# A change to a kernel

A Trainium2 kernel in raw Bass for eight cores. Each change is traced through the code before it is run; then its result is given, and at the end why.

## The inputs

From the reference program:

~~~python
kernel_name = 'mk_xattn_seq_d2_seqx_r8_12c2cf'
~~~

The reference program's inputs, by name, type and shape, before any split over the cores:

~~~text
x: float32 [8, 256, 256]
ctx_2048: float32 [8, 64, 256]
mask_BxS2_ik0: int32 [8, 64]
L0_xattn_ln1_scale: float32 [256]
L0_xattn_ln1_offset: float32 [256]
L0_xattn_wq1: float32 [256, 2048]
L0_xattn_bq1: float32 [2048]
L0_xattn_wk1: float32 [256, 2048]
L0_xattn_bk1: float32 [2048]
L0_xattn_wv1: float32 [256, 2048]
L0_xattn_bv1: float32 [2048]
L0_xattn_wo1: float32 [2048, 256]
L0_xattn_bo1: float32 [256]
L0_xattn_bias_k1: float32 [1, 1, 16, 128]
L0_xattn_bias_v1: float32 [1, 1, 16, 128]
L0_xattn_ln2_scale: float32 [256]
L0_xattn_ln2_offset: float32 [256]
L0_xattn_wq2: float32 [256, 2048]
L0_xattn_bq2: float32 [2048]
L0_xattn_wk2: float32 [256, 2048]
L0_xattn_bk2: float32 [2048]
L0_xattn_wv2: float32 [256, 2048]
L0_xattn_bv2: float32 [2048]
L0_xattn_wo2: float32 [2048, 256]
L0_xattn_bo2: float32 [256]
L0_xattn_bias_k2: float32 [1, 1, 16, 128]
L0_xattn_bias_v2: float32 [1, 1, 16, 128]
L0_xattn_ln_mlp_scale: float32 [256]
L0_xattn_ln_mlp_offset: float32 [256]
L0_xattn_w_fc1: float32 [256, 1024]
L0_xattn_b_fc1: float32 [1024]
L0_xattn_w_fc2: float32 [1024, 256]
L0_xattn_b_fc2: float32 [256]
L1_xattn_q_w: float32 [256, 256]
L1_xattn_q_b: float32 [256]
L1_xattn_kv_w: float32 [256, 512]
L1_xattn_kv_b: float32 [512]
L1_xattn_out_w: float32 [256, 256]
L1_xattn_out_b: float32 [256]
L1_xattn_postnorm_w: float32 [256]
L1_xattn_mlp_w1: float32 [256, 1024]
L1_xattn_mlp_b1: float32 [1024]
L1_xattn_mlp_w2: float32 [1024, 256]
L1_xattn_mlp_b2: float32 [256]
~~~

## The kernel

This version passes the check below. Parts that the changes do not touch are left out, as marked.

~~~python
from contextlib import ExitStack
from concourse import mybir
F32 = mybir.dt.float32
F32R = mybir.dt.float32r
BF16 = mybir.dt.bfloat16
I32 = mybir.dt.int32
ALU = mybir.AluOpType
ACT = mybir.ActivationFunctionType
AX = mybir.AxisListType
P = 128
B, Q, T, D = 8, 256, 64, 256
H, K = 16, 128
LAYERS = 2
DC = D // P
QT = Q // P
T1 = T + 1
GH = 4
NG = H // GH
G = LAYERS * NG
GW = GH * DC * P
KINDS = ("k", "v", "q", "o")
SLOTS = 4
GC = GH * T1
PAIRS = GH // 2
F = 4 * D
FC = F // P
H1, DH = 16, 16
HH = H1 // DC
PAIRS_1 = H1 // 2
PM = PAIRS_1 // DC
N1 = Q + T
LAT_1 = (0, N1 + T)
NR = Q + 2 * T
NORMS = 4
LN_EPS, RMS_EPS = 1e-5, 1e-6
MASKED = -1e30
PRODUCTS = [(0, 0), (0, 1), (1, 0)]
PAIR_ROWS = 2 * DH
ROWS = len(PRODUCTS) * PAIR_ROWS
ROW_MASK = ROWS
ROW_MAX = ROWS + 1
SINGLE = slice(ROWS, P)
KV, FOLD, LOG, VWB, TURN, AV = 0, 1, 3, 5, 6, 7
FC1, FC2 = 1, (0, 6)
CB = 5
QB, KB, VB = (7, 6), (0, 1), 4
LATB = (4, 5)
QS = (4, 6)
KS = ((2, 6), (4, 6))
MAXB, SECOND, CTXB, OUTB = 0, 4, 6, 7
TURN_MAX = (2, 3)
TURN_PV, TURN_ATTN = 2, 3
OUTB_LAST, YB, FREE = 1, (0, 7), 5
WARM_BANK = (KV, FREE)
TURNS = [("kv", 0), ("h", 0), ("kv", 1), ("kv", 2), ("p", 0), ("kv", 3), ("p", 1), ("kv", 4), ("p", 2), ("p", 3), ("kv", 5),
         ("h", 1), ("kv", 6), ("p", 4), ("p", 5), ("p", 7), ("h", 2)]
FC1_PASSES = [(0, 0), (1, 0), (0, 1)]
AHEAD, EARLY = 4, 2
LAG = 3
VALUES_BETWEEN = {5: (0, 0), 6: (0, 2), 7: (1, 0)}
VALUES_AFTER = {5: (0, 1), 7: (1, 1)}
WARM_UP = 10
WARM_NORM, WARM_TURN = (5, 8), 5
CONSTS = {}
_at = 0
for _name, _width in (("bk", LAYERS * H), ("bv", LAYERS * H), ("biask", LAYERS * H), ("biasv", LAYERS * H),
                      ("bq", LAYERS * H), ("norm", NORMS * 2 * DC), ("b1", 2 * FC), ("qb", DC), ("kb", DC), ("head", 2)):
    CONSTS[_name] = (_at, _at + _width)
    _at += _width
NCONST = _at
ROWS_BC = ("b2_0", "b2_1", "vb", "ob")
L1W = ("q", "k", "v", "o")
def build_program(nc, a, out):
    with ExitStack() as ctx:
        def sb(name, shape, dt=F32, c=ctx):
            return c.enter_context(nc.sbuf_tensor(name, shape, dt))
        sems = {}
        def sem(name):
            if name not in sems:
                sems[name] = ctx.enter_context(nc.semaphore(name))
            return sems[name]
        def wait(eng, name, value):
            if value > 0:
                eng.wait_ge(sem(name), value)
        ps = ctx.enter_context(nc.psum_tensor("ps", [P, 8, 512], F32))
        x_sb = sb("x_sb", [P, QT, D])
        ctxT = sb("ctxT", [P, DC, T])
        ident = sb("ident", [P, P])
        ones = sb("ones", [P, P])
        mhalf = sb("mhalf", [P, 1])
# ... lines 91 to 96 left out
        meansq = sb("meansq", [P, QT, 1])
        z_sb = sb("z_sb", [P, QT, D])
        hT = sb("hT", [P, DC, Q])
        hT_hi = sb("hT_hi", [P, DC, Q], F32R)
        hT_lo = sb("hT_lo", [P, DC, Q], F32R)
        ones_r = sb("ones_r", [P, P], F32R)
        warm = sb("warm", [P, 512], BF16)
        warm_act = sb("warm_act", [P, 1])
        mask_i = sb("mask_i", [P, T], I32)
        mask_f = sb("mask_f", [P, T])
        mask_g = sb("mask_g", [P, T])
        l1w = sb("l1w", [P, len(L1W), DC, D])
        mlp0 = ExitStack()
        w_hi0 = sb("w_hi0", [P, 2 * FC * D], F32R, c=mlp0)
        w_lo0 = sb("w_lo0", [P, 2 * FC * D], F32R, c=mlp0)
        mlp0.close()
        q_all = sb("q_all", [P, DC, Q])
        q_hi = sb("q_hi", [P, DC, Q], F32R)
        q_lo = sb("q_lo", [P, DC, Q], F32R)
        latT = sb("latT", [P, DC, Q])
        k_all = sb("k_all", [P, DC, Q])
        k_hi = sb("k_hi", [P, DC, NR], F32R)
        k_lo = sb("k_lo", [P, DC, NR], F32R)
        vlat = sb("vlat", [P, QT, H1, 2, DH])
        mx1 = sb("mx1", [P, QT, PAIRS_1, P - ROWS])
        attn = sb("attn", [P, DC, QT, P])
        aT = sb("aT", [P, DC, Q])
        squares = sb("squares", [P, QT, D])
        out_sb = sb("out_sb", [P, QT, D])
        ring_s = ExitStack()
        ring_0 = sb("ring_0", [P, len(KINDS), GW], c=ring_s)
        ring_s.close()
        Qst = sb("Qst", [P, PAIRS_1, Q], F32R)
        stacker = sb("stacker", [P, 4, PM, P], F32R)
        ring_1 = sb("ring_1", [P, len(KINDS), GW])
        ring_2x = ExitStack()
        ring_2 = sb("ring_2", [P, len(KINDS), GW], c=ring_2x)
        ring_3 = sb("ring_3", [P, len(KINDS), GW], c=ring_2x)
        ring_2x.close()
        w_hi1 = sb("w_hi1", [P, 2 * FC * D], F32R)
        w_lo1 = sb("w_lo1", [P, 2 * FC * D], F32R)
        ring = (ring_0, ring_1, ring_2, ring_3)
        part1 = ExitStack()
        bvd = sb("bvd", [P, LAYERS * H], c=part1)
        kT = sb("kT", [P, LAYERS * H, T1], c=part1)
        vT = sb("vT", [P, LAYERS * H, T], c=part1)
        kv_raw = sb("kv_raw", [P, 2, 2 * GH * T], c=part1)
        bqk = sb("bqk", [P, 2, GC], c=part1)
        bqk_hi = sb("bqk_hi", [P, NG, GC], F32R, c=part1)
# ... lines 146 to 160 left out
        part2 = ExitStack()
        xb = sb("xb", [P, QT, D], c=part2)
        lat = sb("lat", [P, QT, D], c=part2)
        hidden = ExitStack()
        gT = sb("gT", [P, FC, Q], c=hidden)
        gT_hi = sb("gT_hi", [P, FC, Q], F32R, c=hidden)
        gT_lo = sb("gT_lo", [P, FC, Q], F32R, c=hidden)
        hidden.close()
        plat = sb("plat", [P, 2, 2, 2 * QT + 1, Q], c=part2)
        pv_raw = sb("pv_raw", [P, NG, Q], c=part2)
        Kst = sb("Kst", [P, PAIRS_1, 2, N1], F32R, c=part2)
        single = sb("single", [P, 2, N1], c=part2)
        vctx = sb("vctx", [P, H1, 2, DH], c=part2)
        kctx = sb("kctx", [P, DC, T], c=part2)
        rsum = sb("rsum", [P, DC, QT, HH], c=part2)
        part2.close()
        block = ctx.enter_context(nc.Block())
        def out_bank(g):
            return OUTB if g < NG - 1 else OUTB_LAST
        def heads_at(e):
            return slice((1 - e) * T, (1 - e) * T + N1)
        def const(name, lo=0, hi=None):
            first, end = CONSTS[name]
            return consts[:, first + lo:(end if hi is None else first + hi)]
        def heads_of(g):
            return slice(g * GH, (g + 1) * GH)
        def wring(g, kind):
            return ring[g % SLOTS][:, KINDS.index(kind), :]
        def kv_bank(g):
            return TURN if g < G - 1 else KV
        def p_bank(g):
            return KV if g == G - 2 else TURN
        def w_of(g, kind, h, c, lo=0, hi=P):
            at = (h * DC + c) * P
            return wring(g, kind)[:, at + lo:at + hi]
        def w_in(eng, g, kind):
            eng.wait_ge(sem(f"w{kind}_in{g % SLOTS}"), 16 * (g // SLOTS + 1))
        w_full = [ring[n][:].rearrange("p k w -> p (k w)") for n in range(2)]
        w_hi = [w_hi0[:], w_hi1[:]]
        w_lo = [w_lo0[:], w_lo1[:]]
        def fc1_w(w, m, f):
            return w[:, m * F + f * P:m * F + (f + 1) * P]
        def fc2_w(w, f):
            return w[:, DC * F + f * D:DC * F + (f + 1) * D]
        W_PART = tuple(slice(i * FC * D // 2, (i + 1) * FC * D // 2) for i in range(4))
        W_HALF = (slice(0, DC * F), slice(DC * F, DC * F + FC * D))
        x_dram = a["x"].rearrange("(t p) d -> p t d", p=P)
        out_dram = out.rearrange("(t p) d -> p t d", p=P)
        def by_head(t):
            return t.rearrange("p t (h k) -> p t h k", k=T1)
        log_banks = ps[:, LOG:LOG + QT, 0:GC]
        fold_banks = ps[:, FOLD:FOLD + DC, 0:GC]
        @block.sync
        def _(sp):
            def group_loads(g, kinds):
                used = {"k": "kv_mm", "v": "kv_mm", "q": "kfold_mm", "o": "vfold_mm"}
                for kind in kinds:
                    wait(sp, used[kind], g - SLOTS + 1)
                    if kind == "o":
                        wait(sp, "bvw_done", g - SLOTS + 1)
                    sp.dma_start(wring(g, kind), a["wgroups"][g, KINDS.index(kind)]
                                 ).then_inc(sem(f"w{kind}_in{g % SLOTS}"), 16)
# ... lines 223 to 235 left out
            def mlp_loads(n):
                sp.wait_ge(sem("kfold_mm"), SLOTS + n + 1)
                sp.wait_ge(sem("bvw_done"), SLOTS + n + 1)
                sp.wait_ge(sem("vfold_mm"), SLOTS + n + 1)
                for half in range(2):
                    sp.dma_start(w_full[n][:, W_HALF[half]], a["wmlp"][n][:, W_HALF[half]]
                                 ).then_inc(sem(f"mlpw_in{n}{half}"), 16)
            mlp_loads(0)
            sp.dma_start(l1w[:].rearrange("p a c n -> p (a c n)"), a["l1w"]).then_inc(sem("l1w_in"), 16)
            for i in range(len(ROWS_BC)):
                sp.dma_start(rows_bc[:, i, :], a["rows"][i:i + 1, :].partition_broadcast(P)).then_inc(sem("rows_in"), 16)
            mlp_loads(1)
            for qt in range(QT):
                sp.wait_ge(sem("out_made"), qt + 1)
                sp.dma_start(out_dram[:, qt, :], out_sb[:, qt, :]).then_inc(sem("out_done"), 16)
            sp.wait_ge(sem("out_done"), 16 * QT)
        @block.gpsimd
        def _(pool):
            nc.gpsimd.memset(warm[:], 1.0).then_inc(sem("warm_done"), 1)
            nc.gpsimd.memset(ident[:], 0.0).then_inc(sem("ident_zero"), 1)
            nc.gpsimd.memset(rowc[:], 0.0).then_inc(sem("rowc_zero"), 1)
            nc.gpsimd.memset(ones_r[:].bitcast(F32), 1.0)
            nc.gpsimd.memset(mhalf[:], -0.5)
            nc.gpsimd.memset(ones[:], 1.0).then_inc(sem("pool_const"), 1)
            pool.wait_ge(sem("ident_zero"), 1)
            nc.gpsimd.affine_select(out=ident[:], in_=ident[:], compare_op=ALU.not_equal, fill=1.0, base=0,
                                    pattern=[[-1, P]], channel_multiplier=1).then_inc(sem("ident_done"), 1)
            pool.wait_ge(sem("const_in"), 16)
            nc.gpsimd.tensor_copy(kT[:, :, T], const("biask")).then_inc(sem("bias_cols"), 1)
            def root(n):
                pool.wait_ge(sem("vareps_done"), n + 1)
                nc.gpsimd.tensor_tensor(rstd[:], vareps[:], mhalf[:].unsqueeze(1).broadcast_to([P, QT, 1]), ALU.pow
                                        ).then_inc(sem("rstd_done"), 1)
            def low_weights(n, halves):
                for half in halves:
                    pool.wait_ge(sem("w_hi_done"), 4 * n + 2 * half + 2)
                    wait(pool, f"w_lo_done{n}", half)
                    nc.gpsimd.tensor_tensor(w_lo[n][:, W_HALF[half]], w_full[n][:, W_HALF[half]],
                                            w_hi[n][:, W_HALF[half]].bitcast(F32), ALU.subtract
                                            ).then_inc(sem(f"w_lo_done{n}"), 1)
            def query_bias(g):
                pool.wait_ge(sem("kT_done"), g + 1)
                pool.wait_ge(sem("bias_cols"), 1)
                wait(pool, "bqkl_done", g - 1)
                nc.gpsimd.tensor_tensor(bqk[:, g % 2].rearrange("p (h t) -> p h t", t=T1), kT[:, heads_of(g), :],
                                        const("bq", g * GH, (g + 1) * GH).unsqueeze(2).broadcast_to([P, GH, T1]), ALU.mult
                                        ).then_inc(sem("bqk_done"), 1)
                pool.wait_ge(sem("bqkh_done"), g + 1)
                nc.gpsimd.tensor_tensor(bqk_lo[:, g % NG], bqk[:, g % 2], bqk_hi[:, g % NG].bitcast(F32), ALU.subtract
                                        ).then_inc(sem("bqkl_done"), 1)
            def row_constant(g):
                w_in(pool, g, "o")
                wait(pool, "rowc_done", GH * g)
                nc.gpsimd.tensor_tensor(bvw[:], wring(g, "o").rearrange("p (h d) -> p h d", d=D),
                                        const("biasv", g * GH, (g + 1) * GH).unsqueeze(2).broadcast_to([P, GH, D]), ALU.mult
                                        ).then_inc(sem("bvw_done"), 1)
                pool.wait_ge(sem("bvw_done"), g + 1)
                for h in range(GH):
                    wait(pool, "rowc_done", GH * g + h)
                    nc.gpsimd.tensor_tensor(rowc[:, g // NG], rowc[:, g // NG], bvw[:, h], ALU.add
                                            ).then_inc(sem("rowc_done"), 1)
            pool.wait_ge(sem("pool_const"), 1)
# ... lines 298 to 311 left out
            for e in range(2):
                wait(pool, "single_rows", e)
                nc.gpsimd.tensor_copy(single[SINGLE, e, :], ident[SINGLE, ROW_MAX + e:ROW_MAX + e + 1].broadcast_to([P - ROWS, N1])
                                      ).then_inc(sem("single_rows"), 1)
            pool.wait_ge(sem("mask_done"), 1)
            pool.wait_ge(sem("single_rows"), 2)
            row = slice(ROW_MASK, ROW_MASK + 1)
            nc.gpsimd.tensor_copy(single[row].rearrange("p e n -> p (e n)")[:, Q:Q + 2 * T].rearrange("p (e t) -> p e t", t=T),
                                  mask_g[row].unsqueeze(1).broadcast_to([1, 2, T])
                                  ).then_inc(sem("single_rows"), 1)
            pool.wait_ge(sem("single_rows"), 3)
            nc.gpsimd.memset(vctx[:], 0.0).then_inc(sem("vctx_ones"), 1)
            pool.wait_ge(sem("vctx_ones"), 1)
            for e in range(2):
                nc.gpsimd.memset(vctx[e * T:(e + 1) * T, e::2, 1, :], 1.0).then_inc(sem("vctx_ones"), 1)
            pool.wait_ge(sem("vctx_ones"), 3)
            pool.wait_ge(sem("w_lo_v_done"), 2)
            nc.gpsimd.memset(stacker[:].bitcast(F32), 0.0).then_inc(sem("stacker_done"), 1)
            pool.wait_ge(sem("stacker_done"), 1)
            for j, halves in enumerate(PRODUCTS):
                for side, half in enumerate(halves):
                    nc.gpsimd.tensor_copy(stacker[:, 2 * side + half, :, j * PAIR_ROWS:(j + 1) * PAIR_ROWS],
                                          ident[:].rearrange("p (i r) -> p i r", r=PAIR_ROWS)).then_inc(sem("stacker_done"), 1)
            pool.wait_ge(sem("fc2_mm"), QT)
            nc.gpsimd.memset(mx1[:], 0.0).then_inc(sem("mx_zero"), 1)
            pool.wait_ge(sem("mx_zero"), 1)
            nc.gpsimd.memset(mx1[:, :, :, 0:1], -1.0).then_inc(sem("mx_zero"), 1)
            pool.wait_ge(sem("mx_zero"), 2)
            nc.gpsimd.memset(vlat[:, :, :, 1, :], 1.0).then_inc(sem("vlat_ones"), 1)
            pool.wait_ge(sem("vlat_ones"), 1)
            for m in range(DC):
                nc.gpsimd.tensor_copy(Qst[SINGLE, m * PM:(m + 1) * PM, :].rearrange("p i q -> p (i q)"),
                                      ident[SINGLE, ROW_MASK:ROW_MASK + 1].broadcast_to([P - ROWS, PM * Q])
                                      ).then_inc(sem("q_single"), 1)
                pool.wait_ge(sem("q_single"), m + 1)
                if m == 0:
                    for full, high, low, name in ((k_all[:, 1, :], k_hi[:, 1, T:T + Q], k_lo[:, 1, T:T + Q], "k"),
                                                  (q_all[:, 1, :], q_hi[:, 1, :], q_lo[:, 1, :], "q")):
                        pool.wait_ge(sem(f"{name}_all"), DC)
                        nc.gpsimd.tensor_copy(high, full).then_inc(sem(f"{name}1_hi"), 1)
                        pool.wait_ge(sem(f"{name}1_hi"), 1)
                        nc.gpsimd.tensor_tensor(low, full, high.bitcast(F32), ALU.subtract).then_inc(sem(f"{name}1_lo"), 1)
                        pool.wait_ge(sem(f"{name}1_lo"), 1)
            low_weights(1, (0, 1))
            root(3)
        @block.tensor
        def _(pe):
            def mm(o, w, r, start=True, stop=True, **k):
                return pe.matmul(o, w, r, start=start, stop=stop, **k)
            def turn_bank_free(kind, i):
                at = TURNS.index((kind, i))
                if at:
                    before, n = TURNS[at - 1]
                    name, each = {"h": ("hT_done", DC), "kv": ("vT_done", 1), "p": ("ptl_done", 1)}[before]
                    pe.wait_ge(sem(name), each * (n + 1))
            def A(g):
                wait(pe, "kvraw_done", g)
                for n, kind in enumerate("kv"):
                    w_in(pe, g, kind)
                    w = wring(g, kind).rearrange("p (i e c k) -> p i e c k", i=PAIRS, e=2, c=DC)
                    for c in range(DC):
                        for e in range(2):
                            ins = mm(ps[T * e:T * e + T, KV, n * GH * T:(n + 1) * GH * T].rearrange("p (i k) -> p i k", k=K),
                                     ctxT[:, c, :], w[:, :, e, c, :], c == 0, c == DC - 1)
                ins.then_inc(sem("kv_mm"), 1)
            def Tkv(g):
                pe.wait_ge(sem("kvraw_done"), g + 1)
                if kv_bank(g) == TURN:
                    turn_bank_free("kv", g)
                for i in range(2 * PAIRS):
                    ins = pe.transpose(ps[:, kv_bank(g), i * P:(i + 1) * P], kv_raw[:, g % 2, i * P:(i + 1) * P], ident[:])
                ins.then_inc(sem("kvt_mm"), 1)
            def Bk(g):
                w_in(pe, g, "q")
                pe.wait_ge(sem("kT_done"), g + 1)
                wait(pe, "wkl_done", g)
                for h in range(GH):
                    for m in range(DC):
                        ins = mm(ps[:, FOLD + m, h * T1:(h + 1) * T1], w_of(g, "q", h, m), kT[:, g * GH + h, :])
                ins.then_inc(sem("kfold_mm"), 1)
            def C(g):
                w_in(pe, g, "o")
                pe.wait_ge(sem("vT_done"), g + 1)
                wait(pe, "vwl_done", g)
                for j in range(PAIRS):
                    for e in range(2):
                        h = 2 * j + e
                        ins = mm(ps[T * e:T * e + T, VWB, j * D:(j + 1) * D], vT[:, g * GH + h, :],
                                 wring(g, "o")[:, h * D:(h + 1) * D])
                ins.then_inc(sem("vfold_mm"), 1)
            def E(g):
# ... lines 403 to 406 left out
                for qt in range(QT):
                    rows = slice(qt * P, (qt + 1) * P)
                    for n, w in enumerate((WK_hi, WK_lo)):
                        for m in range(DC):
                            mm(ps[:, LOG + qt, 0:GC], hT_hi[:, m, rows], w[:, g % NG, m, :], n == 0 and m == 0, False)
                    for b in (bqk_hi, bqk_lo):
                        mm(ps[:, LOG + qt, 0:GC], ones_r[:], b[:, g % NG, :], False, False)
                    pe.wait_ge(sem("hTl_done"), DC * (g // NG + 1))
                    for m in range(DC):
                        ins = mm(ps[:, LOG + qt, 0:GC], hT_lo[:, m, rows], WK_hi[:, g % NG, m, :], False, m == DC - 1)
                ins.then_inc(sem("logit_mm"), 1)
            def Ft(g):
                pe.wait_ge(sem("pn_done"), g + 1)
                if p_bank(g) == TURN:
                    turn_bank_free("p", g)
                else:
                    pe.wait_ge(sem("vT_done"), G)
                for j in range(PAIRS):
                    for qt in range(QT):
                        ins = pe.transpose(ps[:, p_bank(g), j * Q + qt * P:j * Q + (qt + 1) * P],
                                           pn[:, g % 2, qt, j * P:(j + 1) * P], ident[:])
                ins.then_inc(sem("p_mm"), 1)
            def Gv(g):
                pe.wait_ge(sem("ptl_done"), g + 1)
                pe.wait_ge(sem("vwl_done"), g + 1)
                if g == NG:
                    pe.wait_ge(sem("z_done"), 2 * QT)
                for qt in range(QT):
                    rows = slice(qt * P, (qt + 1) * P)
                    for j in range(PAIRS):
                        for n, (p, w) in enumerate(((pT_hi, VW_hi), (pT_lo, VW_hi), (pT_hi, VW_lo))):
                            ins = mm(ps[:, AV, qt * D:(qt + 1) * D], p[:, g % 2, j, rows], w[:, g % NG, j, :],
                                     False, g % NG == NG - 1 and (j, n) == (PAIRS - 1, 2), skip_group_check=True)
                ins.then_inc(sem("av_mm"), 1)
            def X():
                pe.wait_ge(sem("x_in"), 16)
                for qt in range(QT):
                    mm(ps[:, AV, qt * D:(qt + 1) * D], ident[:], x_sb[:, qt, :], qt == 0, False, skip_group_check=True)
            def R(layer):
                pe.wait_ge(sem("rowc_done"), GH * NG * (layer + 1))
                for qt in range(QT):
                    mm(ps[:, AV, qt * D:(qt + 1) * D], ones[:], rowc[:, layer], False, False, skip_group_check=True)
            def turn_norm(n):
                if n < NORMS - 1:
                    turn_bank_free("h", n)
                else:
                    pe.wait_ge(sem("pctx_done"), PAIRS_1)
                for qt in range(QT):
                    pe.wait_ge(sem("z_done"), QT * n + qt + 1)
                    for m in range(DC):
                        ins = pe.transpose(ps[:, TURN, m * Q + qt * P:m * Q + (qt + 1) * P], z_sb[:, qt, m * P:(m + 1) * P],
                                           ident[:])
                ins.then_inc(sem("h_mm"), 1)
            def keep_warm(count, bank):
                for _ in range(count):
                    mm(ps[:, bank, :], warm[:, 0:P], warm[:])
# ... lines 463 to 478 left out
            def mlp(n):
# ... lines 480 to 497 left out
                def fc2(f):
# ... lines 499 to 505 left out
                    for qt in range(QT):
                        rows = slice(qt * P, (qt + 1) * P)
                        for j, (g, w) in enumerate(((gT_hi, w_hi), (gT_lo, w_hi), (gT_hi, w_lo))):
                            ins = mm(ps[:, FC2[qt], 0:D], g[:, f, rows], fc2_w(w[n], f), f == 0 and j == 0,
                                     f == FC - 1 and j == 2)
                        if f == FC - 1:
# ... lines 512 to 523 left out
            def context():
                pe.wait_ge(sem("l1w_in"), 16)
                pe.wait_ge(sem("vwl_done"), G)
                for m in range(DC):
                    for c in range(DC):
                        mm(ps[:, CB, m * T:(m + 1) * T], kw[:, c, m * P:(m + 1) * P], ctxT[:, c, :], c == 0, c == DC - 1)
                for e in range(2):
                    for c in range(DC):
                        ins = mm(ps[e * T:(e + 1) * T, CB, DC * T:DC * T + D], ctxT[:, c, :], vw[:, c, :], c == 0, c == DC - 1)
                ins.then_inc(sem("vc_mm"), 1)
            context()
# ... lines 535 to 537 left out
            for u in range(QT):
                pe.wait_ge(sem("lat_done"), u + 1)
                for m in range(DC):
                    ins = pe.transpose(ps[:, LATB[m], u * P:(u + 1) * P], lat[:, u, m * P:(m + 1) * P], ident[:])
                    if u == QT - 1:
                        ins.then_inc(sem("lat_t_mm"), 1)
            pe.wait_ge(sem("latT_done"), DC)
            for m in range(DC):
                for bank, w, made in ((KB[m], kw, "kk_mm"), (QB[m], qw, "q_mm")):
                    for c in range(DC):
                        ins = mm(ps[:, bank, 0:Q], w[:, c, m * P:(m + 1) * P], latT[:, c, :], c == 0, c == DC - 1)
                    ins.then_inc(sem(made), 1)
            def stack_q(m):
                pe.wait_ge(sem(f"q{m}_lo"), 1)
                if m:
                    pe.wait_ge(sem("kst_a_done"), 2)
                for i in range(PM):
                    for n, part in enumerate((q_hi, q_lo)):
                        ins = mm(ps[:, QS[m] + i // 2, (i % 2) * Q:(i % 2 + 1) * Q], stacker[:, n, i, :], part[:, m, :], n == 0, n == 1)
                    if i % 2:
                        ins.then_inc(sem("qs_mm"), 1)
            def stack_k(m, half):
                pe.wait_ge(sem(f"k{m}_lo"), 1)
                pe.wait_ge(sem("kc_lo"), DC)
                pe.wait_ge(sem("stacker_done"), 1 + 2 * len(PRODUCTS))
                if m == 0:
                    wait(pe, "q_all", DC * half)
                else:
                    pe.wait_ge(sem("qst_done"), 2 * (1 + half))
                    pe.wait_ge(sem("vl_done"), 1)
                for b in range(2):
                    for n, part in enumerate((k_hi, k_lo)):
                        ins = mm(ps[:, KS[m][half] + b, 0:NR], stacker[:, 2 + n, 2 * half + b, :], part[:, m, :], n == 0, n == 1)
                ins.then_inc(sem("ks_mm"), 1)
            stack_k(0, 0); stack_q(0); stack_k(0, 1)
            def latent_values(u):
                if u == 0:
                    pe.wait_ge(sem("qst_done"), 1)
                for c in range(DC):
                    ins = mm(ps[:, VB, u * D:(u + 1) * D], latT[:, c, u * P:(u + 1) * P], vw[:, c, :], c == 0, c == DC - 1)
                if u == QT - 1:
                    ins.then_inc(sem("vl_mm"), 1)
            def first(n):
                i, qt = divmod(n, QT)
                if n == 0:
                    pe.wait_ge(sem("kconst_done"), PAIRS_1)
                    pe.wait_ge(sem("q_single"), 1)
                    pe.wait_ge(sem("qst_done"), 1)
                    pe.wait_ge(sem("k_all"), DC)
                if n in (0, QT):
                    pe.wait_ge(sem("kst_d_done"), 2 * i + 2)
                if n == 2 * QT:
                    pe.wait_ge(sem("qst_done"), 2)
                    pe.wait_ge(sem("kst_a_done"), 2)
                if n == QT * PM:
                    pe.wait_ge(sem("q_single"), DC)
                    pe.wait_ge(sem("qst_done"), 2 * DC)
                    pe.wait_ge(sem("kst_a_done"), 6)
                wait(pe, "mx_done", n - 1)
                for e in range(2):
                    ins = mm(ps[:, MAXB + 2 * (n % 2) + e, 0:N1], Qst[:, i, qt * P:(qt + 1) * P], Kst[:, i, e, :])
                ins.then_inc(sem("max_mm"), 1)
            def turn_max(i):
                pe.wait_ge(sem("mx_done"), QT * (i + 1))
                for qt in range(QT):
                    ins = mm(ps[SINGLE, TURN_MAX[qt], N1:N1 + P], mx1[:, qt, i, :], ident[:])
                ins.then_inc(sem("mxt_mm"), 1)
            def second(i):
                pe.wait_ge(sem("qmax_done"), i + 1)
                if i == 0:
                    pe.wait_ge(sem("kst_a_done"), 6)
                keys = Kst[:, i].rearrange("p e n -> p (e n)")
                for e in range(2):
                    if i:
                        pe.wait_ge(sem("plat_done"), 2 * i - 1 + e)
                    for c in range(QT):
                        ins = mm(ps[:, SECOND + e, c * Q:(c + 1) * Q], keys[:, LAT_1[e] + c * P:LAT_1[e] + (c + 1) * P], Qst[:, i, :])
                    ins.then_inc(sem("lat_mm"), 1)
                wait(pe, "pctx_done", i)
                mm(ps[:, CTXB, 0:Q], keys[:, Q:Q + 2 * T], Qst[:, i, :]).then_inc(sem("ctxp_mm"), 1)
            def values(g, blocks=range(QT + 1), heads=range(GH)):
                if blocks[0] == 0:
                    pe.wait_ge(sem("plat_done"), 2 * (2 * g + heads[-1] // 2 + 1))
                    pe.wait_ge(sem("pctx_done"), 2 * g + heads[-1] // 2 + 1)
                    if out_bank(g) == OUTB:
                        wait(pe, "raw_done", g)
                    if g == 0:
                        pe.wait_ge(sem("vl_done"), 1)
                        pe.wait_ge(sem("vc_done"), 2)
                for c in blocks:
                    for i in heads:
                        s, e = divmod(i, 2)
                        v = vlat[:, c, GH * g + i] if c < QT else vctx[:, GH * g + i]
                        p = plat[:, g % 2, s, 2 * e + c if c < QT else 2 * QT, :]
                        ins = mm(ps[32 * i:32 * i + 32, out_bank(g), 0:Q], v.rearrange("p r d -> p (r d)"), p, c == 0, c == QT)
                if blocks[-1] == QT and heads[-1] == GH - 1:
                    ins.then_inc(sem("o_mm"), 1)
            def turn_values(m):
                pe.wait_ge(sem("raw_done"), 2 * m + 2)
                pe.wait_ge(sem("qmax_done"), PAIRS_1)
                wait(pe, "attn_done", m)
                for u in range(QT):
                    for g in range(2):
                        ins = pe.transpose(ps[:, TURN_PV, u * D + g * P:u * D + (g + 1) * P],
                                           pv_raw[:, 2 * m + g, u * P:(u + 1) * P], ident[:])
                ins.then_inc(sem("pv_turned"), 1)
            def turn_attn(m):
                pe.wait_ge(sem("attn_done"), m + 1)
                wait(pe, "aT_done", m)
                for u in range(QT):
                    ins = pe.transpose(ps[:, TURN_ATTN, u * P:(u + 1) * P], attn[:, m, u, :], ident[:])
                ins.then_inc(sem("attn_turned"), 1)
            first(0); latent_values(0)
            pe.wait_ge(sem("kst_d_done"), 4)
            first(1); latent_values(1)
            first(2); stack_q(1); turn_max(0); first(3)
            stack_k(1, 0); stack_k(1, 1)
            for i in range(2, PAIRS_1):
                first(2 * i)
                if i > LAG:
                    second(i - LAG)
                if i in VALUES_BETWEEN:
                    group, part = VALUES_BETWEEN[i]
                    values(group, (part,))
                turn_max(i - 1); first(2 * i + 1)
                if i == LAG:
                    second(0)
                if i in VALUES_AFTER:
                    group, part = VALUES_AFTER[i]
                    values(group, (part,))
            second(PAIRS_1 - 3)
            turn_max(PAIRS_1 - 1)
            values(1, (2,))
            second(PAIRS_1 - 2)
            values(2, (0,))
            turn_values(0)
            second(PAIRS_1 - 1)
            values(2, (1, 2))
            def residual_rows(u):
                pe.wait_ge(sem("xb_done"), 2)
                if u == 0:
                    pe.wait_ge(sem("mx_done"), QT * PAIRS_1)
                else:
                    pe.wait_ge(sem("raw_done"), NG - 1)
                mm(ps[:, YB[u], 0:D], ident[:], xb[:, u, :], True, False)
            def out_rows(c):
                pe.wait_ge(sem("aT_done"), c + 1)
                for u in range(QT):
                    ins = mm(ps[:, YB[u], 0:D], aT[:, c, u * P:(u + 1) * P], ow[:, c, :], False, c == DC - 1)
                    if c == DC - 1:
                        ins.then_inc(sem("y_mm"), 1)
            values(NG - 1, heads=(0, 1))
            turn_attn(0)
            values(NG - 1, heads=(2, 3))
            residual_rows(0)
            turn_values(1)
            residual_rows(1)
            out_rows(0)
            turn_attn(1)
            out_rows(1)
            mlp(1)
        @block.scalar
        def _(act):
            A_ = nc.scalar.activation
            def wk_hi(g):
                act.wait_ge(sem("kfold_mm"), g + 1)
                wait(act, "logit_mm", g - NG + 1)
                A_(WK_hi[:, g % NG], fold_banks, ACT.Copy).then_inc(sem("wkh_done"), 1)
            def kv_out(g):
                act.wait_ge(sem("kv_mm"), g + 1)
                wait(act, "kvt_mm", g - 1)
                A_(kv_raw[:, g % 2], ps[:, KV, :], ACT.Copy).then_inc(sem("kvraw_done"), 1)
            def bqk_high(g):
                act.wait_ge(sem("bqk_done"), g + 1)
                wait(act, "logit_mm", g - NG + 1)
                A_(bqk_hi[:, g % NG], bqk[:, g % 2], ACT.Copy).then_inc(sem("bqkh_done"), 1)
            def vw_hi(g):
                act.wait_ge(sem("vfold_mm"), g + 1)
                wait(act, "av_mm", g - NG + 1)
                A_(VW_hi[:, g % NG].rearrange("p j d -> p (j d)"), ps[:, VWB, :], ACT.Copy).then_inc(sem("vwh_done"), 1)
            def exp(g):
                act.wait_ge(sem("sub_done"), g + 1)
                A_(p_sb[:, g % 2], p_sb[:, g % 2], ACT.Exp, scale=float(K) ** -0.5).then_inc(sem("exp_done"), 1)
            def pt_hi(g):
                act.wait_ge(sem("p_mm"), g + 1)
                wait(act, "av_mm", g - 1)
                A_(pT_hi[:, g % 2].rearrange("p j q -> p (j q)"), ps[:, p_bank(g), :], ACT.Copy).then_inc(sem("pth_done"), 1)
            def turned_norm(n):
                act.wait_ge(sem("h_mm"), n + 1)
                first = CONSTS["norm"][0] + n * 2 * DC
                for m in range(DC):
                    ins = A_(hT[:, m, :], ps[:, TURN, m * Q:(m + 1) * Q], ACT.Identity,
                             scale=consts[:, first + m:first + m + 1], bias=consts[:, first + DC + m:first + DC + m + 1])
                    ins.then_inc(sem("hT_done"), 1)
            def w_high(n, part):
                act.wait_ge(sem(f"mlpw_in{n}{part // 2}"), 16)
                A_(w_hi[n][:, W_PART[part]], w_full[n][:, W_PART[part]], ACT.Copy).then_inc(sem("w_hi_done"), 1)
            act.wait_ge(sem("pool_const"), 1)
            A_(warm_act[:], ones[:, 0:1], ACT.Exp)
# ... lines 737 to 746 left out
            act.wait_ge(sem("bvw_done"), G)
            for part in range(len(W_PART)):
                w_high(1, part)
            def mlp(n, func):
                turned_norm(LAYERS + n)
# ... lines 752 to 759 left out
                for f in range(FC):
# ... lines 761 to 763 left out
                    if n == 0:
                        act.wait_ge(sem("single_rows"), 3)
                        A_(Kst[SINGLE, f], single[SINGLE], ACT.Copy).then_inc(sem("kconst_done"), 1)
            act.wait_ge(sem("av_mm"), G)
            act.wait_ge(sem("vareps_done"), LAYERS + 1)
# ... lines 769 to 776 left out
            def q_stacked(m):
                for b in range(2):
                    act.wait_ge(sem("qs_mm"), 2 * m + b + 1)
                    A_(Qst[0:ROWS, m * PM + 2 * b:m * PM + 2 * b + 2, :].rearrange("p i q -> p (i q)"), ps[0:ROWS, QS[m] + b, :], ACT.Copy
                       ).then_inc(sem("qst_done"), 1)
            def k_stacked(m, half):
                act.wait_ge(sem("ks_mm"), 2 * m + half + 1)
                for e in range(2):
                    A_(Kst[0:ROWS, m * PM + 2 * half:m * PM + 2 * half + 2, e, :], ps[0:ROWS, KS[m][half]:KS[m][half] + 2, heads_at(e)], ACT.Copy,
                       scale=const("head", e, e + 1)[0:ROWS]).then_inc(sem("kst_a_done"), 1)
            q_stacked(0); k_stacked(0, 1)
            A_(warm_act[:], ones[:, 0:1], ACT.Exp)
            q_stacked(1); k_stacked(1, 0); k_stacked(1, 1)
            def exps(i):
                g, s = divmod(i, 2)
                wait(act, "o_mm", g - 1)
                for e in range(2):
                    act.wait_ge(sem("lat_mm"), 2 * i + e + 1)
                    A_(plat[:, g % 2, s, e * QT:(e + 1) * QT, :].rearrange("p c q -> p (c q)"), ps[:, SECOND + e, :], ACT.Exp,
                       scale=1.0 / DH).then_inc(sem("plat_done"), 1)
                act.wait_ge(sem("ctxp_mm"), i + 1)
                A_(plat[:, g % 2, s, 2 * QT, :], ps[:, CTXB, 0:Q], ACT.Exp, scale=1.0 / DH).then_inc(sem("pctx_done"), 1)
            def raw(g):
                act.wait_ge(sem("o_mm"), g + 1)
                A_(pv_raw[:, g, :], ps[:, out_bank(g), 0:Q], ACT.Copy).then_inc(sem("raw_done"), 1)
            def turned_attn(m):
                act.wait_ge(sem("attn_turned"), m + 1)
                A_(aT[:, m, :], ps[:, TURN_ATTN, 0:Q], ACT.Copy).then_inc(sem("aT_done"), 1)
# ... lines 805 to 819 left out
        def _(dve):
            V = nc.vector
            def kv_turned(g):
                dve.wait_ge(sem("kvt_mm"), g + 1)
                for n, (dst, bias, made) in enumerate(((kT, const("bk"), "kT_done"), (vT, bvd[:], "vT_done"))):
                    V.tensor_tensor(dst[:, heads_of(g), 0:T],
                                    ps[:, kv_bank(g), n * GH * T:(n + 1) * GH * T].rearrange("p (h t) -> p h t", t=T),
                                    bias[:, heads_of(g)].unsqueeze(2).broadcast_to([P, GH, T]), ALU.add).then_inc(sem(made), 1)
            def wk_lo(g):
                dve.wait_ge(sem("wkh_done"), g + 1)
                V.tensor_tensor(WK_lo[:, g % NG], fold_banks, WK_hi[:, g % NG].bitcast(F32), ALU.subtract
                                ).then_inc(sem("wkl_done"), 1)
            def vw_lo(g):
                dve.wait_ge(sem("vwh_done"), g + 1)
                V.tensor_tensor(VW_lo[:, g % NG].rearrange("p j d -> p (j d)"), ps[:, VWB, :],
                                VW_hi[:, g % NG].rearrange("p j d -> p (j d)").bitcast(F32), ALU.subtract
                                ).then_inc(sem("vwl_done"), 1)
            def pt_lo(g):
                dve.wait_ge(sem("pth_done"), g + 1)
                V.tensor_tensor(pT_lo[:, g % 2].rearrange("p j q -> p (j q)"), ps[:, p_bank(g), :],
                                pT_hi[:, g % 2].rearrange("p j q -> p (j q)").bitcast(F32), ALU.subtract
                                ).then_inc(sem("ptl_done"), 1)
            def maxima(g):
                dve.wait_ge(sem("logit_mm"), g + 1)
                V.tensor_reduce(mx[:, g % 2], by_head(log_banks), AX.X, ALU.max).then_inc(sem("mxl_done"), 1)
            def less_max(g):
                dve.wait_ge(sem("mxl_done"), g + 1)
                V.tensor_tensor(by_head(p_sb[:, g % 2]), by_head(log_banks),
                                mx[:, g % 2].unsqueeze(3).broadcast_to([P, QT, GH, T1]), ALU.subtract
                                ).then_inc(sem("sub_done"), 1)
            def sums(g):
                dve.wait_ge(sem("exp_done"), g + 1)
                V.tensor_reduce(sm[:, g % 2], by_head(p_sb[:, g % 2]), AX.X, ALU.add).then_inc(sem("sum_done"), 1)
                dve.wait_ge(sem("sum_done"), g + 1)
                V.reciprocal(rs[:, g % 2], sm[:, g % 2]).then_inc(sem("rs_done"), 1)
            def weights(g):
                dve.wait_ge(sem("rs_done"), g + 1)
                wait(dve, "p_mm", g - 1)
                V.tensor_tensor(pn[:, g % 2].rearrange("p t (h k) -> p t h k", k=T), by_head(p_sb[:, g % 2])[:, :, :, 0:T],
                                rs[:, g % 2].unsqueeze(3).broadcast_to([P, QT, GH, T]), ALU.mult).then_inc(sem("pn_done"), 1)
            x_sum = ps[:, AV, :].rearrange("p (t d) -> p t d", t=QT)
            norm_source = (x_sb[:], x_sum, x_sum)
            def norm_stats(n):
                if n:
                    dve.wait_ge(sem("av_mm"), NG * n)
                for qt in range(QT):
                    V.bn_stats(stats[:, qt, :], norm_source[n][:, qt, :]).then_inc(sem("stats_done"), 1)
                for qt in range(QT):
                    dve.wait_ge(sem("stats_done"), QT * n + qt + 1)
                    V.bn_aggr(meanvar[:, qt, :], stats[:, qt, :]).then_inc(sem("var_done"), 1)
                dve.wait_ge(sem("var_done"), QT * (n + 1))
                V.tensor_scalar(vareps[:], meanvar[:, :, 1:2], LN_EPS, None, ALU.add).then_inc(sem("vareps_done"), 1)
            def norm_rows(n):
                dve.wait_ge(sem("rstd_done"), n + 1)
                wait(dve, "h_mm", n)
                for qt in range(QT):
                    if n < NORMS - 1:
                        ins = V.tensor_scalar(z_sb[:, qt, :], norm_source[n][:, qt, :], meanvar[:, qt, 0:1], rstd[:, qt, :],
                                              ALU.subtract, ALU.mult)
                    else:
                        ins = V.tensor_scalar(z_sb[:, qt, :], ps[:, YB[qt], 0:D], rstd[:, qt, :], None, ALU.mult)
                    ins.then_inc(sem("z_done"), 1)
            def norm_halves(n):
                for m in range(DC):
                    dve.wait_ge(sem("hT_done"), DC * n + m + 1)
                    V.tensor_copy(hT_hi[:, m, :], hT[:, m, :]).then_inc(sem("hTh_done"), 1)
                    dve.wait_ge(sem("hTh_done"), DC * n + m + 1)
                    V.tensor_tensor(hT_lo[:, m, :], hT[:, m, :], hT_hi[:, m, :].bitcast(F32), ALU.subtract
                                    ).then_inc(sem("hTl_done"), 1)
# ... lines 889 to 912 left out
            vb3 = vb_row.rearrange("p (h d) -> p h d", d=DH)
            def low_weights(part):
                dve.wait_ge(sem("w_hi_done"), part + 1)
                V.tensor_tensor(w_lo[0][:, W_PART[part]], w_full[0][:, W_PART[part]], w_hi[0][:, W_PART[part]].bitcast(F32),
                                ALU.subtract).then_inc(sem("w_lo_v_done"), 1)
            def mlp(n, src, dst, made):
# ... lines 919 to 922 left out
                norm_halves(LAYERS + n)
                V.tensor_tensor(xb[:], src, rows_bc[:, n, :].unsqueeze(1).broadcast_to([P, QT, D]), ALU.add
                                ).then_inc(sem("xb_done"), 1)
                if n == 0:
                    dve.wait_ge(sem("kctx_done"), 1)
                    dve.wait_ge(sem("vctx_ones"), 3)
                    for e in range(2):
                        rows = slice(e * T, (e + 1) * T)
                        V.tensor_tensor(vctx[rows, e::2, 0, :],
                                        ps[rows, CB, DC * T:DC * T + D].rearrange("p (h d) -> p h d", d=DH)[:, e::2],
                                        vb3[rows, e::2], ALU.add).then_inc(sem("vc_done"), 1)
                for f in range(FC):
                    k = n * FC + f + 1
# ... lines 936 to 949 left out
            def halves(full, high, low, name, count):
                V.tensor_copy(high, full).then_inc(sem(f"{name}_hi"), 1)
                dve.wait_ge(sem(f"{name}_hi"), count)
                V.tensor_tensor(low, full, high.bitcast(F32), ALU.subtract).then_inc(sem(f"{name}_lo"), 1)
            dve.wait_ge(sem("kctx_done"), 1)
            for m in range(DC):
                both = [part[:, m, :].rearrange("p (a t) -> p a t", t=T)[:, 0::NR // T - 1] for part in (k_hi, k_lo)]
                halves(kctx[:, m, :].unsqueeze(1).broadcast_to([P, 2, T]), *both, "kc", m + 1)
            dve.wait_ge(sem("k_all"), 1)
            halves(k_all[:, 0, :], k_hi[:, 0, T:T + Q], k_lo[:, 0, T:T + Q], "k0", 1)
            dve.wait_ge(sem("q_all"), 1)
            halves(q_all[:, 0, :], q_hi[:, 0, :], q_lo[:, 0, :], "q0", 1)
            dve.wait_ge(sem("ks_mm"), 1)
            for i in range(2):
                for e in range(2):
                    V.tensor_scalar(Kst[0:ROWS, i, e, :], ps[0:ROWS, KS[0][0] + i, heads_at(e)], const("head", e, e + 1)[0:ROWS], None,
                                    ALU.mult).then_inc(sem("kst_d_done"), 1)
            def latent_values():
                dve.wait_ge(sem("vl_mm"), 1)
                dve.wait_ge(sem("vlat_ones"), 1)
                for u in range(QT):
                    ins = V.tensor_tensor(vlat[:, u, :, 0, :], ps[:, VB, u * D:(u + 1) * D].rearrange("p (h d) -> p h d", d=DH),
                                          vb3, ALU.add)
                ins.then_inc(sem("vl_done"), 1)
            def maximum(n):
                i, qt = divmod(n, QT)
                dve.wait_ge(sem("max_mm"), n + 1)
                V.tensor_reduce(mx1[:, qt, i, 1:3], ps[:, MAXB + 2 * (n % 2):MAXB + 2 * (n % 2) + 2, 0:N1], AX.X, ALU.max
                                ).then_inc(sem("mx_done"), 1)
            def max_rows(i):
                dve.wait_ge(sem("mxt_mm"), i + 1)
                dve.wait_ge(sem("q_single"), i // PM + 1)
                if i < PAIRS_1 - 1:
                    dve.wait_ge(sem("max_mm"), QT * (i + 2))
                V.tensor_scalar(Qst[SINGLE, i, :].rearrange("p (t q) -> p t q", t=QT), ps[SINGLE, TURN_MAX[0]:TURN_MAX[1] + 1, N1:N1 + P],
                                -1.0, None, ALU.mult).then_inc(sem("qmax_done"), 1)
            dve.wait_ge(sem("mx_zero"), 2)
            maximum(0); maximum(1); latent_values()
            for i in range(1, PAIRS_1):
                maximum(2 * i); max_rows(i - 1); maximum(2 * i + 1)
            max_rows(PAIRS_1 - 1)
            dve.wait_ge(sem("lat_done"), QT)
            V.tensor_tensor(xb[:], lat[:], ob_row.unsqueeze(1).broadcast_to([P, QT, D]), ALU.add).then_inc(sem("xb_done"), 1)
            for m in range(DC):
                dve.wait_ge(sem("pv_turned"), m + 1)
                heads = ps[:, TURN_PV, :].rearrange("p (u h r) -> p u h r", u=QT, r=2 * DH)
                V.reciprocal(rsum[:, m], heads[:, :, :, DH]).then_inc(sem("rsum_done"), 1)
                dve.wait_ge(sem("rsum_done"), m + 1)
                V.tensor_tensor(attn[:, m].rearrange("p u (h d) -> p u h d", d=DH), heads[:, :, :, 0:DH],
                                rsum[:, m].unsqueeze(3).broadcast_to([P, QT, HH, DH]), ALU.mult).then_inc(sem("attn_done"), 1)
            dve.wait_ge(sem("square_done"), QT)
            V.tensor_scalar(vareps[:], meansq[:], RMS_EPS, None, ALU.add).then_inc(sem("vareps_done"), 1)
            mlp(1, lat[:], out_sb, "out_made")
def kernel(**inputs):
    import numpy as np
    import concourse.bacc as bacc
    from concourse.bass_utils import run_bass_kernel_spmd
    v = {k: np.asarray(x) for k, x in inputs.items()}
    l0, l1 = "L0_xattn_", "L1_xattn_"
    def cols(w):
        return w.reshape(-1, P).T
    groups = []
    for n in range(LAYERS):
# ... lines 1013 to 1029 left out
    shared = {
        "wgroups": np.concatenate(groups, 0),
        "bo": np.stack([v[f"{l0}bo{n + 1}"] for n in range(LAYERS)]).reshape(1, LAYERS, D),
        "consts": np.concatenate([packed[name] for name in CONSTS], 1),
        "rows": np.stack([v[l0 + "b_fc2"], v[l1 + "mlp_b2"], v[l1 + "kv_b"][1::2], v[l1 + "out_b"]]),
        "wmlp": np.stack([np.concatenate([rows_of(v[a]), rows_of(v[b])], 1)
                          for a, b in ((l0 + "w_fc1", l0 + "w_fc2"), (l1 + "mlp_w1", l1 + "mlp_w2"))]),
# ... lines 1037 to 1043 left out
    aps = {k: nc.dram_tensor(f"in_{k}", x.shape, mybir.dt.from_np(x.dtype), kind="ExternalInput").ap()
           for k, x in in_maps[0].items()}
    out = nc.dram_tensor("out_0", (Q, D), F32, kind="ExternalOutput").ap()
    build_program(nc, aps, out)
    r = run_bass_kernel_spmd(nc, [{f"in_{k}": x for k, x in m.items()} for m in in_maps], core_ids=list(range(B)))
    return np.stack([r.results[b]["out_0"] for b in range(B)])
~~~

## The check

Each version is built for the chip and then run in the instruction-level simulator with its race detector on. The run must end, and the outputs must be finite and agree with the reference within bounds. A version can fail by a data race, a semaphore race, a deadlock, NaN or inf, wrong values, a read of memory that it has not written, or a refusal by the build. The simulator fills memory that was never written with NaN and refuses most reads of bytes that still belong to an earlier tile.

## Change 1, to the kernel above

~~~diff
--- before.py
+++ after.py
@@ -56,9 +56,10 @@
          ("h", 1), ("kv", 6), ("p", 4), ("p", 5), ("p", 7), ("h", 2)]
 FC1_PASSES = [(0, 0), (1, 0), (0, 1)]
 AHEAD, EARLY = 4, 2
-LAG = 3
-VALUES_BETWEEN = {5: (0, 0), 6: (0, 2), 7: (1, 0)}
-VALUES_AFTER = {5: (0, 1), 7: (1, 1)}
+EARLY_TURNS = 2
+SECOND_BEFORE = {3: 1, 4: 2, 5: 3}
+SECOND_AFTER = {2: 0, 5: 4, 6: 5, 7: 6}
+VALUES = {4: (0, (0,)), 5: (0, (1, 2)), 6: (1, (0, 1)), 7: (1, (2,))}
 WARM_UP = 10
 WARM_NORM, WARM_TURN = (5, 8), 5
 CONSTS = {}
@@ -182,6 +183,10 @@
         def const(name, lo=0, hi=None):
             first, end = CONSTS[name]
             return consts[:, first + lo:(end if hi is None else first + hi)]
+        def max_turned(i):
+            if i < EARLY_TURNS:
+                return ps[:, TURN_MAX[0]:TURN_MAX[1] + 1, N1:N1 + P]
+            return ps[:, CTXB, Q:2 * Q].rearrange("p (t q) -> p t q", t=QT)
         def heads_of(g):
             return slice(g * GH, (g + 1) * GH)
         def wring(g, kind):
@@ -599,8 +604,12 @@
                 ins.then_inc(sem("max_mm"), 1)
             def turn_max(i):
                 pe.wait_ge(sem("mx_done"), QT * (i + 1))
+                if i >= EARLY_TURNS:
+                    pe.wait_ge(sem("qmax_done"), i)
+                    pe.wait_ge(sem("kst_a_done"), 6)
                 for qt in range(QT):
-                    ins = mm(ps[SINGLE, TURN_MAX[qt], N1:N1 + P], mx1[:, qt, i, :], ident[:])
+                    rows = mx1[:, qt, i, :].unsqueeze(1).broadcast_to([P, P // (P - ROWS), P - ROWS])
+                    ins = pe.matmul(max_turned(i)[:, qt, :], rows, ident[:], is_transpose=True)
                 ins.then_inc(sem("mxt_mm"), 1)
             def second(i):
                 pe.wait_ge(sem("qmax_done"), i + 1)
@@ -652,27 +661,22 @@
             first(1); latent_values(1)
             first(2); stack_q(1); turn_max(0); first(3)
             stack_k(1, 0); stack_k(1, 1)
+            first(4)
             for i in range(2, PAIRS_1):
-                first(2 * i)
-                if i > LAG:
-                    second(i - LAG)
-                if i in VALUES_BETWEEN:
-                    group, part = VALUES_BETWEEN[i]
-                    values(group, (part,))
                 turn_max(i - 1); first(2 * i + 1)
-                if i == LAG:
-                    second(0)
-                if i in VALUES_AFTER:
-                    group, part = VALUES_AFTER[i]
-                    values(group, (part,))
-            second(PAIRS_1 - 3)
+                if i in SECOND_BEFORE:
+                    second(SECOND_BEFORE[i])
+                if i in VALUES:
+                    values(*VALUES[i])
+                if i < PAIRS_1 - 1:
+                    first(2 * i + 2)
+                if i in SECOND_AFTER:
+                    second(SECOND_AFTER[i])
             turn_max(PAIRS_1 - 1)
-            values(1, (2,))
-            second(PAIRS_1 - 2)
             values(2, (0,))
-            turn_values(0)
             second(PAIRS_1 - 1)
             values(2, (1, 2))
+            turn_values(0)
             def residual_rows(u):
                 pe.wait_ge(sem("xb_done"), 2)
                 if u == 0:
@@ -979,9 +983,9 @@
             def max_rows(i):
                 dve.wait_ge(sem("mxt_mm"), i + 1)
                 dve.wait_ge(sem("q_single"), i // PM + 1)
-                if i < PAIRS_1 - 1:
+                if i < EARLY_TURNS:
                     dve.wait_ge(sem("max_mm"), QT * (i + 2))
-                V.tensor_scalar(Qst[SINGLE, i, :].rearrange("p (t q) -> p t q", t=QT), ps[SINGLE, TURN_MAX[0]:TURN_MAX[1] + 1, N1:N1 + P],
+                V.tensor_scalar(Qst[SINGLE, i, :].rearrange("p (t q) -> p t q", t=QT), max_turned(i)[SINGLE],
                                 -1.0, None, ALU.mult).then_inc(sem("qmax_done"), 1)
             dve.wait_ge(sem("mx_zero"), 2)
             maximum(0); maximum(1); latent_values()
~~~

### Trace

1. The diff, hunk by hunk.
   - Constants: `LAG`, `VALUES_BETWEEN` and `VALUES_AFTER` go; `EARLY_TURNS`, `SECOND_BEFORE`, `SECOND_AFTER` and `VALUES` come in.
   - `max_turned(i)`: banks 2 and 3, columns 320:448, for i below 2; otherwise bank `CTXB` = 6, columns 256:512.
   - `turn_max`: new waits on `qmax_done` and `kst_a_done` for i at least 2; a replicated stationary operand and `is_transpose=True`; output on all 128 partitions.
   - Main PE loop: a new order of `first`, `turn_max`, `second` and `values`; `turn_values(0)` moves later.
   - `max_rows`: the `max_mm` wait is kept only for i below 2; the source is `max_turned(i)[SINGLE]`.

2. Shapes. `ROWS` = 3·32 = 96, so `SINGLE` is 96:128 and `P - ROWS` = 32. `mx1[:, qt, i, :]` is [128, 32] and becomes [128, 4, 32], or 128 stationary columns. `ident` has 128 moving columns. The output `max_turned(i)[:, qt, :]` is [128, 128], and partitions 96:128 hold the fourth copy of the 32 rows, which is what `max_rows` reads. Each output lies inside one 512-column bank. Pool fills `mx1` before `mx_zero` reaches 2, DVE waits for that, and `mx_done` carries it to PE. The source is written. Whether the builder takes a zero-step 3-D stationary operand is not stated by the Trainium skill; the element pattern itself is along the partition, and dim 0 is an ordinary row step.

3. Early turns, banks 2 and 3. Is `turn_max(1)` ordered after the DVE read of `max_rows(0)`? It waits `mx_done` >= 4, which is `maximum(3)`; DVE runs `maximum(2); max_rows(0); maximum(3)`. `max_rows(0)` waits `max_mm` >= 4, and `max_rows(1)` waits `max_mm` >= 6, so `first(3)` and `first(5)` have left banks 2 and 3 before the reads. `first(7)` waits `mx_done` >= 6, that is `maximum(5)`, issued after `max_rows(1)`. The added partitions 0:96 touch columns 320:448 only, which `maximum` does not read. This part closes.

4. What did the `max_mm` wait guard? `first` writes columns 0:320 and the turned maxima sit at 320:448, so the bytes are disjoint. The wait keeps a PE write and a DVE read off one bank. The Trainium skill's PSUM page says that two engines on the same bank and quadrant collide even at disjoint columns, and that the guard must be by bank.

5. New PE order. After `first(4)`:
   - i=2: `turn_max(1)`, `first(5)`, `first(6)`, `second(0)`.
   - i=3: `turn_max(2)`, `first(7)`, `second(1)`, `first(8)`.
   - i=4: `turn_max(3)`, `first(9)`, `second(2)`, `values(0,(0,))`, `first(10)`.
   - i=7: `turn_max(6)`, `first(15)`, `values(1,(2,))`, `second(6)`.
   - Then `turn_max(7)`, `values(2,(0,))`, `second(7)`.

   `SECOND_BEFORE` precedes `VALUES` within a trip. At i=5 this gives `second(3)`, `values(0,(1,2))`, `second(4)`; at i=6 `values(1,(0,1))`, `second(5)`.

6. Deadlock? `turn_max(2)` waits `qmax_done` >= 2; `max_rows(1)` needs `mxt_mm` >= 2 and `max_mm` >= 6, both issued earlier at i=2. `kst_a_done` reaches 6 from three `k_stacked` calls of two increments, all fed by earlier stacks. `second(1)` needs `qmax_done` >= 2 and `plat_done` >= 1, 2. `values(0,(0,))` needs `plat_done` >= 4 and `pctx_done` >= 2, and `second(1)` is out. `exps(4)` needs `o_mm` >= 1, made before `second(4)`. `exps(6)` needs `o_mm` >= 2, made at i=7 before `second(6)`. `values(1,(0,1))` needs `raw_done` >= 1 with `second(0)` to `second(4)` issued, the same number as before the change. The ACT main order is in lines left out, but no printed line forms a cycle. `turn_values(0)` comes later, after its inputs can be made.

7. Bank 6, ACT against PE. `second(0)` ends with `mm(ps[:, CTXB, 0:Q], ...)` and `ctxp_mm` = 1. ACT then runs `A_(plat[...], ps[:, CTXB, 0:Q], ACT.Exp, ...)`, which makes `pctx_done` 1. Next on PE is `turn_max(2)`, writing `ps[:, 6, 256:512]`. Does it wait for that ACT read? Its waits are `mx_done` >= 6, `qmax_done` >= 2 and `kst_a_done` >= 6. The first two are DVE counts over pairs up to 2 and 1, with no dependence on `exps(0)`. The third belongs to the K stacks, which ACT finished before `exps`. Nothing requires `pctx_done` >= 1. The PE write and the ACT read are on one bank and all quadrants, unordered.

8. Bank 6, PE against DVE. `turn_max(2)` brings `mxt_mm` to 3, and DVE `max_rows(2)` reads `ps[96:128, 6, 256:512]`. PE goes on to `first(7)`, which waits `mx_done` >= 6; this counts `maximum(5)`, before `max_rows(2)` on DVE. Then `second(1)` waits `qmax_done` >= 2, the count of `max_rows(1)`; before its context matmul it waits `pctx_done` >= 1. None of these needs `qmax_done` = 3, so `mm(ps[:, 6, 0:256], ...)` may write while `max_rows(2)` reads quadrant 3 of that bank. In the earlier design this kind of overlap was held off by the `max_mm` wait, now gone for i at least 2, with no counterpart for `ctxp_mm`.

9. Does a later count close it on a middle trip? For i=4, `turn_max(3)` waits `qmax_done` >= 3, so the previous DVE read is ordered before this write. `exps(1)` reading bank 6 is not: `pctx_done` >= 2 is first asked for by `values(0,(0,))` or `second(2)`, both after `turn_max(3)`. `second(2)` waits `qmax_done` >= 3, not 4, so `max_rows(3)` also stays open. The last trip: `turn_max(7)` follows `second(6)` with no `pctx_done` >= 7 between them. The gap recurs throughout.

10. ACT and DVE reads. `max_rows(2)` and `exps(0)`'s context read both name quadrant 3 of bank 6, and no semaphore joins them. The PSUM page counts read against read as a collision too.

11. Values of bytes. The columns 0:256 and 256:512 do not overlap, and an fp32 transpose keeps the values. Each context matmul is a single start-and-stop write, so cleared written-bits do no harm. A check by bytes alone would find nothing; a check by bank would.

12. Weighing. The shapes, early turns, wait counts and `values` order close. The faults are the missing orders on bank 6: `turn_max(2)` against the `exps(0)` context read is met first in program order, and `second(1)` against `max_rows(2)` follows. Both lack any semaphore path on every schedule; whether they overlap in time depends on engine pace. The broadcast stationary operand is a lesser risk of refusal. The forecast is a PSUM bank conflict.

Verdict before the run: it fails with a data race (chance of passing: 21 in 100).

### Result

The version was refused by the build.

~~~text
AssertionError: matmul: the stationary operand (lhsT) lowers to [[512, 128], [0, 4], [1, 32]], which must be a [K, M] pattern with exactly one free dimension (got 3 dims including the partition dim); slice or rearrange lhsT so its free dims merge (the compiler back end: "RHS AP can only have one free dimension")
  line 1051, in kernel: build_program(nc, aps, out)
  line 362, in build_program: @block.tensor
  line 662, in _: first(2); stack_q(1); turn_max(0); first(3)
  line 612, in turn_max: ins = pe.matmul(max_turned(i)[:, qt, :], rows, ident[:], is_transpose=True)
~~~

## Trying a fix

The build refuses the stationary operand of the first `turn_max(0)`. The line `rows = mx1[:, qt, i, :].unsqueeze(1).broadcast_to(...)`, added by the change, gives partition step 512, then [0, 4] and [1, 32]. A zero step cannot merge with a unit step, so two free dimensions remain where one is allowed. One repair is 128 contiguous columns whose last 32 are the wanted block. Blocks laid out by n = QT * i + qt, behind three padding blocks, give that: the window's earlier blocks are already written. Widening every block to 128 would cost 6 KiB per partition instead of 384 bytes. Steps 7, 8 and 10 also hold for bank 6: `turn_max` needs `pctx_done` for every `second` issued, and the context matmul needs `qmax_done` for every turn issued.

~~~diff
--- before.py
+++ after.py
@@ -58,4 +58,5 @@
 AHEAD, EARLY = 4, 2
 EARLY_TURNS = 2
+PADS = P // (P - ROWS) - 1
 SECOND_BEFORE = {3: 1, 4: 2, 5: 3}
 SECOND_AFTER = {2: 0, 5: 4, 6: 5, 7: 6}
@@ -120,5 +121,5 @@
         k_lo = sb("k_lo", [P, DC, NR], F32R)
         vlat = sb("vlat", [P, QT, H1, 2, DH])
-        mx1 = sb("mx1", [P, QT, PAIRS_1, P - ROWS])
+        mx1 = sb("mx1", [P, PADS + QT * PAIRS_1, P - ROWS])
         attn = sb("attn", [P, DC, QT, P])
         aT = sb("aT", [P, DC, Q])
@@ -341,5 +342,5 @@
             nc.gpsimd.memset(mx1[:], 0.0).then_inc(sem("mx_zero"), 1)
             pool.wait_ge(sem("mx_zero"), 1)
-            nc.gpsimd.memset(mx1[:, :, :, 0:1], -1.0).then_inc(sem("mx_zero"), 1)
+            nc.gpsimd.memset(mx1[:, :, 0:1], -1.0).then_inc(sem("mx_zero"), 1)
             pool.wait_ge(sem("mx_zero"), 2)
             nc.gpsimd.memset(vlat[:, :, :, 1, :], 1.0).then_inc(sem("vlat_ones"), 1)
@@ -603,4 +604,5 @@
                     ins = mm(ps[:, MAXB + 2 * (n % 2) + e, 0:N1], Qst[:, i, qt * P:(qt + 1) * P], Kst[:, i, e, :])
                 ins.then_inc(sem("max_mm"), 1)
+            issued = {"turn": 0, "second": 0}
             def turn_max(i):
                 pe.wait_ge(sem("mx_done"), QT * (i + 1))
@@ -608,8 +610,11 @@
                     pe.wait_ge(sem("qmax_done"), i)
                     pe.wait_ge(sem("kst_a_done"), 6)
+                    wait(pe, "pctx_done", issued["second"])
                 for qt in range(QT):
-                    rows = mx1[:, qt, i, :].unsqueeze(1).broadcast_to([P, P // (P - ROWS), P - ROWS])
-                    ins = pe.matmul(max_turned(i)[:, qt, :], rows, ident[:], is_transpose=True)
+                    n = QT * i + qt
+                    rows = mx1[:, n:n + PADS + 1, :].rearrange("p b r -> p (b r)")
+                    ins = pe.transpose(max_turned(i)[:, qt, :], rows, ident[:])
                 ins.then_inc(sem("mxt_mm"), 1)
+                issued["turn"] += 1
             def second(i):
                 pe.wait_ge(sem("qmax_done"), i + 1)
@@ -624,5 +629,7 @@
                     ins.then_inc(sem("lat_mm"), 1)
                 wait(pe, "pctx_done", i)
+                wait(pe, "qmax_done", issued["turn"])
                 mm(ps[:, CTXB, 0:Q], keys[:, Q:Q + 2 * T], Qst[:, i, :]).then_inc(sem("ctxp_mm"), 1)
+                issued["second"] += 1
             def values(g, blocks=range(QT + 1), heads=range(GH)):
                 if blocks[0] == 0:
@@ -977,7 +984,6 @@
                 ins.then_inc(sem("vl_done"), 1)
             def maximum(n):
-                i, qt = divmod(n, QT)
                 dve.wait_ge(sem("max_mm"), n + 1)
-                V.tensor_reduce(mx1[:, qt, i, 1:3], ps[:, MAXB + 2 * (n % 2):MAXB + 2 * (n % 2) + 2, 0:N1], AX.X, ALU.max
+                V.tensor_reduce(mx1[:, PADS + n, 1:3], ps[:, MAXB + 2 * (n % 2):MAXB + 2 * (n % 2) + 2, 0:N1], AX.X, ALU.max
                                 ).then_inc(sem("mx_done"), 1)
             def max_rows(i):
~~~

Each window is 128 contiguous fp32 columns and its last block lands on partitions 96:128, which `max_rows` reads. The bank 6 counts are all made by work issued earlier: before `turn_max(6)` six `second` calls are out, and `max_rows` never needs a later `first`. Left risks are 384 more bytes per partition in a nearly full SBUF, and the left-out ACT order, which would deadlock if `raw(1)` stood before `exps(5)`. Both look unlikely. Chance of passing: 80 in 100.

The patched version passed the check.

The run confirms that the window of four adjacent blocks builds and gives right values; the patched version was not run on a chip. The patch cures the fault and keeps the change's order and bank 6. No run tested the added bank 6 waits alone. They give up overlap between turns, context reads and context matmuls; `second(0)` waits for `turn_max(1)`'s maxima, though those use banks 2 and 3. "Nearly full SBUF" guesses at left-out lines.

## Why change 1 failed

The deciding rule comes from the build's message: a stationary operand is a [K, M] pattern with exactly one free dimension. Two dimensions of more than one element merge only when the outer step equals the inner step times the inner count, so a repeat never merges with a run of more than one element that it repeats. Before the change, `mx1[:, qt, i, :]` was a single unit-step run and met the rule. The build stops before any wait or bank order is examined.

On a chip. The build refuses this version, so no program exists and nothing reaches a chip.

The trace in hindsight. Step 2 went wrong. It counted [128, 4, 32] as "128 stationary columns", then left open "Whether the builder takes a zero-step 3-D stationary operand", and step 12 ranked it "a lesser risk of refusal". The printed code gave a strong hint. The stationary operands written out in the printed calls reduce to one free run or one even stride, such as `ones[:]` or `v.rearrange("p r d -> p (r d)")`, where the row and value axes are flattened by hand. Asking whether the two free dimensions merge would have shown that they do not.

Steps 7 to 10 name a second fault, on bank 6. It was never run alone, since the build stopped first, so no result shows whether the check would have reported it. The patched version keeps the later turns on that bank and orders them: `turn_max` waits for the context reads of the `second` calls issued so far, and the context matmul waits for the `max_rows` reads of the turns issued so far. The same two waits keep the two reads of step 10 apart, because a turn stands between them in one direction and a context matmul in the other.

To carry over. When a change feeds a matmul's stationary operand through `broadcast_to` or another reshaped view, write out its step and count pairs and check that the free dimensions merge into one, before tracing semaphores or banks.
